# Rescheduling the layer-0 product sums and the layer-2 contraction in the TensorE stream of a hand-synchronised three-layer CIN kernel

A Trainium2 kernel in raw Bass, reviewed for correctness before it was run.

## The reference

~~~python
import numpy as np
import jax
import jax.numpy as jnp
def _softmax(x, axis=-1):
    return jax.nn.softmax(x, axis=axis)
def _gelu(x):
    return jax.nn.gelu(x, approximate=True)
def _silu(x):
    return jax.nn.silu(x)
def _sigmoid(x):
    return jax.nn.sigmoid(x)
def _layernorm(x, axis=-1, eps=1e-5):
    m = jnp.mean(x, axis=axis, keepdims=True)
    v = jnp.var(x, axis=axis, keepdims=True)
    return (x - m) / jnp.sqrt(v + eps)
def _scatter_add(tgt, idx, src, axis=0):
    return tgt.at[idx].add(src)
def _segment_sum(src, seg, n):
    return jax.ops.segment_sum(src, seg, n)
kernel_name = 'mk_rec_standalone_d1_rec_c916c6'
def setup_inputs(seed: int = 0):
    np.random.seed(seed)
    _w = jnp.asarray
    def _rec_inputs():
        import jax
        import jax.numpy as jnp
        _rk = jax.random.key(seed)
        r_embedded_features = -0.000611745 + 1.00059 * jax.random.normal(jax.random.fold_in(_rk, 1), (1024, 39, 16), jnp.float32)
        return r_embedded_features
    r_embedded_features = _rec_inputs()
    def _L0_rec_setup():
        import jax, jax.numpy as jnp
        import numpy as np
        B, F0, D = (4096, 39, 16)
        CIN = [128, 128, 128]
        def _cin_layer(X0, Xi, W, b):
            H = W.shape[0]
            F0_, Fi = (X0.shape[1], Xi.shape[1])
            Wr = W.reshape(H, F0_, Fi)
            return jnp.einsum('hjk,bjd,bkd->bhd', Wr, X0, Xi) + b[None, :, None]
        key = jax.random.key(seed)
        ks = jax.random.split(key, 4)
        x = jax.random.normal(ks[0], (B, F0, D), dtype=jnp.float32)
        fields = [F0] + CIN
        inp = {'embedded_features': x}
        for i in range(len(CIN)):
            cin = F0 * fields[i]
            cout = fields[i + 1]
            kw = jax.random.fold_in(ks[1], i)
            inp[f'W{i}'] = jax.random.normal(kw, (cout, cin), dtype=jnp.float32) / np.sqrt(cin)
            inp[f'b{i}'] = jnp.zeros((cout,), dtype=jnp.float32)
        return inp
    _L0_rec_all = _L0_rec_setup()
    _L0_rec_in = {k: v for k, v in _L0_rec_all.items() if k in ('W0', 'b0', 'W1', 'b1', 'W2', 'b2', )}
    del _L0_rec_all
    return {
        "r_embedded_features": r_embedded_features,
        "L0_rec_W0": _L0_rec_in["W0"],
        "L0_rec_b0": _L0_rec_in["b0"],
        "L0_rec_W1": _L0_rec_in["W1"],
        "L0_rec_b1": _L0_rec_in["b1"],
        "L0_rec_W2": _L0_rec_in["W2"],
        "L0_rec_b2": _L0_rec_in["b2"],
    }
def reference(r_embedded_features, L0_rec_W0, L0_rec_b0, L0_rec_W1, L0_rec_b1, L0_rec_W2, L0_rec_b2):
    import jax
    import jax.numpy as jnp
    def _L0_rec_ref(embedded_features, W0, b0, W1, b1, W2, b2):
        import jax, jax.numpy as jnp
        import numpy as np
        B, F0, D = (4096, 39, 16)
        CIN = [128, 128, 128]
        def _cin_layer(X0, Xi, W, b):
            H = W.shape[0]
            F0_, Fi = (X0.shape[1], Xi.shape[1])
            Wr = W.reshape(H, F0_, Fi)
            return jnp.einsum('hjk,bjd,bkd->bhd', Wr, X0, Xi) + b[None, :, None]
        X0 = embedded_features
        Ws = [(W0, b0), (W1, b1), (W2, b2)]
        Xi = X0
        res = []
        for W, b in Ws:
            Xi = _cin_layer(X0, Xi, W, b)
            res.append(Xi.sum(axis=2))
        return jnp.concatenate(res, axis=1)
    y = _L0_rec_ref(r_embedded_features, L0_rec_W0, L0_rec_b0, L0_rec_W1, L0_rec_b1, L0_rec_W2, L0_rec_b2)
    return y
_drawn_inputs = setup_inputs
def setup_inputs(seed=0):
    import zlib
    import numpy as np
    out = dict(_drawn_inputs(seed))
    spreads = {'L0_rec_b0': (0.0, 0.1), 'L0_rec_b1': (0.0, 0.1), 'L0_rec_b2': (0.0, 0.1)}
    factors = {}
    for name, (base, spread) in spreads.items():
        noise = np.random.default_rng([zlib.crc32(name.encode()), seed]).standard_normal(out[name].shape)
        drawn = base * np.exp(spread * noise) if base else spread * noise
        out[name] = jnp.asarray(drawn.astype(out[name].dtype))
    for name, factor in factors.items():
        out[name] = (out[name] * factor).astype(out[name].dtype)
    return out
~~~

## The kernel before

This version deadlocked:

~~~text
DeadlockException: Deadlock detected!
simulate(): machine quiescent with 27 timeline(s) still parked — deadlock:
  core 0 I-2098: parked on SemWait { wait: SyncWait { sync_type: semaphore, id: 128, ant_name: Some("s_z"), wait_mode: sem_ge_reg, wait_value: None, wait_reg: Some("Activation_tmp_2095") }, receive_overhead_ns: 4 }
  core 0 I-3264: parked on SemWait { wait: SyncWait { sync_type: semaphore, id: 149, ant_name: Some("s_r"), wait_mode: sem_ge_reg, wait_value: None, wait_reg: Some("DVE_tmp_3260") }, receive_overhead_ns: 11 }
  core 0 I-4807: parked on SemWait { wait: SyncWait { sync_type: semaphore, id: 140, ant_name: Some("s_act"), wait_mode: sem_ge_reg, wait_value: None, wait_reg: Some("Pool_tmp_4803") }, receive_overhead_ns: 8 }
  core 0 I-5527: parked on SemWait { wait: SyncWait { sync_type: semaphore, id: 134, ant_name: Some("s_out0"), wait_mode: sem_ge_reg, wait_value: None, wait_reg: Some("SP_tmp_171") }, receive_overhead_ns: 0 }
  core 0 I-703: parked on DeviceAcquire { device: Engine { engine: PE, component: WAIT_STAGE }, role: OTHER, parts: DeviceParts { mask: 65535, mode: 0 } }
  core 0 I-703: parked on SemWait { wait: SyncWait { sync_type: semaphore, id: 139, ant_name: Some("s_dve"), wait_mode: sem_ge_reg, wait_value: None, wait_reg: Some("PE_tmp_700") }, receive_overhead_ns: 29 }
  core 0 I-704: parked on DeviceAcquire { device: Engine { engine: PE, component: WAIT_STAGE }, role: OTHER, parts: DeviceParts { mask: 65535, mode: 0 } }
[cut]
~~~

~~~python
from contextlib import ExitStack
import concourse.bass as bass
import numpy as np
from concourse import mybir
P = 128
BATCH, FIELDS, EMB = 1024, 39, 16
HID = 128
COLS = BATCH * EMB
TILE_B = P // EMB
STEP = 512
TILES = STEP // P
NSTEPS = COLS // STEP
PER_TRIP = 4
TRIPS = NSTEPS // PER_TRIP
TRIP_TILES = PER_TRIP * TILES
TRIP_B = TRIP_TILES * TILE_B
COPIES = P // FIELDS
ROWS = COPIES * FIELDS
EXTRA = P - ROWS
FULL = (FIELDS + 1) // 2 // COPIES
GROUPS = FULL + 1
FIRST_EXTRA = FULL * COPIES
def product_pairs():
    seen, tiles = set(), []
    for t in range(FULL):
        rows = [(k, (k + COPIES * t + c) % FIELDS) for c in range(COPIES) for k in range(FIELDS)]
        extra = [(k, (k + FIRST_EXTRA + t) % FIELDS) for k in range(EXTRA)]
        if FIRST_EXTRA + t > FIELDS - FIRST_EXTRA:
            extra = [None] * EXTRA
        tiles.append(rows + extra)
        seen.update(frozenset(pair) for pair in tiles[-1] if pair)
    return tiles, [(k, j) for k in range(FIELDS) for j in range(k, FIELDS) if frozenset((k, j)) not in seen]
FULL_PAIRS, LEFT = product_pairs()
NL, LOW_ROW = len(LEFT), 64
LAST_ROWS = 3 * NL
LAST_PAIRS = LEFT + LEFT[:LOW_ROW - NL] + LEFT + LEFT[LOW_ROW - NL:]
CJ = 4
CHUNKS = -(-FIELDS // CJ)
JX = FIELDS + 1
ACT_CHUNKS = tuple(range(0, CHUNKS, 2))
DVE_CHUNKS = tuple(range(1, CHUNKS, 2))
NA = len(ACT_CHUNKS)
ND = sum(min(CJ, FIELDS - CJ * c) for c in DVE_CHUNKS)
BANKS = 4
FORM_AT = [4 * g for g in range(GROUPS)]
ROUND_AT = [r + 1 for r in FORM_AT]
LOW_AT = [r + 2 for r in FORM_AT]
SUM_AT = [r + 6 for r in FORM_AT]
X1_AT = SUM_AT[-1] + 2
OUT0_AT = X1_AT + 5
SPLIT_AT, PAIR_AT, SAVE_AT = 6, 4, 6
R_FROM, R_CHUNKS = CHUNKS + 9, 10
F32 = mybir.dt.float32
F32R = mybir.dt.float32r
ALU = mybir.AluOpType
ACT = mybir.ActivationFunctionType
AX_X = mybir.AxisListType.X
def fields_of(c):
    return slice(CJ * c, min(CJ * c + CJ, FIELDS))
def own_chunk(chunks, at):
    return min(t * CHUNKS + c for t in range(TILES) for c in chunks if t * CHUNKS + c >= at)
def act_through(tile, c):
    return NA * (tile + 1) + ACT_CHUNKS.index(c) + 1
def dve_through(tile, c):
    return ND * (tile + 1) + sum(fields_of(k).stop - fields_of(k).start for k in DVE_CHUNKS if k <= c)
def cin_kernel(nc, x_twice, x_rep, x_last, x_row, w0a, w0b, w1, w2, b0, b1, b2, out):
    with ExitStack() as ctx:
        def sb(name, shape, dt=F32):
            return ctx.enter_context(nc.sbuf_tensor(name, shape, dt))
        def psum(name, shape):
            return ctx.enter_context(nc.psum_tensor(name, shape, F32))
        def sem(name):
            return ctx.enter_context(nc.semaphore(name))
        y = [psum(f"y{b}", [P, CJ, HID]) for b in range(BANKS)]
        z = psum("z", [P, STEP])
        x1_ps = psum("x1_ps", [P, STEP])
        pair_ps = psum("pair_ps", [P, TILE_B, JX])
        r_ps = psum("r_ps", [P, TRIP_B])
        w0_a = sb("w0_a", [P, GROUPS, HID])
        w0_b = sb("w0_b", [P, GROUPS, HID])
        w0_h = sb("w0_h", [P, GROUPS, HID], F32R)
        w0_l = sb("w0_l", [P, GROUPS, HID], F32R)
        w1_h = sb("w1_h", [P, FIELDS, HID], F32R)
        w1_l = sb("w1_l", [P, FIELDS, HID], F32R)
        w2_s = sb("w2_s", [P, FIELDS, HID])
        b0_s = sb("b0_s", [P, 1])
        b0_16 = sb("b0_16", [P, 1])
        b1_row = sb("b1_row", [P, HID])
        b2_s = sb("b2_s", [P, 1])
        b2_16 = sb("b2_16", [P, 1])
        xs = [sb(f"xs{p}", [P, FULL, STEP]) for p in range(2)]
        xr = [sb(f"xr{p}", [P, STEP]) for p in range(2)]
        xl = [sb(f"xl{p}", [LAST_ROWS, 2, STEP]) for p in range(2)]
        xn = [sb(f"xn{p}", [P, TILES, JX]) for p in range(2)]
        xn_h = [sb(f"xn_h{p}", [P, TILES, JX], F32R) for p in range(2)]
        xn_l = [sb(f"xn_l{p}", [P, TILES, JX], F32R) for p in range(2)]
        diag_h = [sb(f"diag_h{p}", [P, TILES, TILE_B, JX], F32R) for p in range(2)]
        diag_l = [sb(f"diag_l{p}", [P, TILES, TILE_B, JX], F32R) for p in range(2)]
        x1_h = [sb(f"x1_h{p}", [P, STEP], F32R) for p in range(2)]
        x1_l = [sb(f"x1_l{p}", [P, STEP], F32R) for p in range(2)]
        z_h = [sb(f"z_h{p}", [P, STEP], F32R) for p in range(2)]
        z_l = [sb(f"z_l{p}", [P, STEP], F32R) for p in range(2)]
        acc_d = [sb(f"acc_d{p}", [P, 2, HID]) for p in range(2)]
        acc_a = [sb(f"acc_a{p}", [P, CJ, HID]) for p in range(2)]
        prod = [sb(f"prod{p}", [P, CJ, HID]) for p in range(NA - 1)]
        x2 = [sb(f"x2_{p}", [P, HID]) for p in range(2)]
        x2_h = [sb(f"x2_h{p}", [P, HID], F32R) for p in range(2)]
        x2_l = [sb(f"x2_l{p}", [P, HID], F32R) for p in range(2)]
        pair = sb("pair", [P, JX, TRIP_B])
        w1_f = pair[:, 0:FIELDS, :]
        out0 = sb("out0", [P, BATCH + STEP // EMB])
        out1 = sb("out1", [P, TRIP_B + BATCH])
        out2 = sb("out2", [P, TRIP_B + BATCH])
        s_w0_in = sem("s_w0_in")
        s_consts = sem("s_consts")
        s_w1 = [sem(f"s_w1_{q}") for q in range(CHUNKS)]
        s_w2 = sem("s_w2")
        s_first = [sem(f"s_first{q}") for q in range(2)]
        s_x = [sem(f"s_x{p}") for p in range(2)]
        s_xn = [sem(f"s_xn{p}") for p in range(2)]
        s_diag = [sem(f"s_diag{p}") for p in range(2)]
        s_clear = sem("s_clear")
        s_w0 = sem("s_w0")
        s_w0h = sem("s_w0h")
        s_w0l = sem("s_w0l")
        s_w1h = sem("s_w1h")
        s_w1l = sem("s_w1l")
        s_ones = sem("s_ones")
        s_z = sem("s_z")
        s_zh = sem("s_zh")
        s_zl = sem("s_zl")
        s_sum0 = sem("s_sum0")
        s_x1h = sem("s_x1h")
        s_x1l = sem("s_x1l")
        s_out0 = sem("s_out0")
        s_y = [sem(f"s_y{b}") for b in range(BANKS)]
        s_dve = sem("s_dve")
        s_act = sem("s_act")
        s_chain = sem("s_chain")
        s_x2 = sem("s_x2")
        s_x2h = sem("s_x2h")
        s_x2l = sem("s_x2l")
        s_xnh = sem("s_xnh")
        s_xnl = sem("s_xnl")
        s_pair = sem("s_pair")
        s_pair_sb = sem("s_pair_sb")
        s_r = sem("s_r")
        s_out1 = sem("s_out1")
        s_out2 = sem("s_out2")
        s_last = sem("s_last")
        s_store = sem("s_store")
        block = ctx.enter_context(nc.Block())
        z_first = [z[:, :], y[0][:, :, :].rearrange("p j h -> p (j h)")]
        LOW_AFTER = 2
        CHAIN = NA + 1
        XCOLS = x_twice.shape[1]
        X_LOADS, DIAG_LOADS = 16 * (COPIES + 3), 16 * 2 * TILE_B
        FIRST_TILES = 2
        def filled(i, q):
            return PER_TRIP * TILES * CHUNKS // BANKS * i + q // BANKS + 1
        @block.sync
        def _(sp):
            def load_shifted(g, par, start, stop, done):
                cols = bass.ds(g * STEP, STEP)
                for c in range(COPIES + 1):
                    n, shift, each = ((FIELDS, COPIES * start + c, COPIES) if c < COPIES else
                                      (EXTRA, FIRST_EXTRA + start, 1))
                    rows = x_twice[shift:shift + n, cols]
                    src = bass.AP(tensor=rows.tensor, offset=rows.offset,
                                  ap=[[XCOLS, n], [each * XCOLS, stop - start], [1, STEP]])
                    sp.dma_start(xs[par][c * FIELDS:c * FIELDS + n, start:stop, :], src).then_inc(done, 16)
            def load_plain(g, par, done):
                sp.dma_start(xr[par][:, :], x_rep[:, bass.ds(g * STEP, STEP)]).then_inc(done, 16)
            def load_last(g, par, done):
                sp.dma_start(xl[par][:, :, :], x_last[:, :, bass.ds(g * STEP, STEP)]).then_inc(done, 16)
            def load_x(g, par):
                load_shifted(g, par, 0, FULL, s_x[par])
                load_plain(g, par, s_x[par])
                load_last(g, par, s_x[par])
            def load_xn(g, par):
                sp.dma_start(xn[par][:, :, :], x_row[bass.ds(g * P, P), :, :]).then_inc(s_xn[par], 16)
            def place_diag(g, par):
                sp.wait_ge(s_xnl, g + 1)
                for diag, parts in ((diag_h, xn_h), (diag_l, xn_l)):
                    for b in range(TILE_B):
                        rows = slice(b * EMB, (b + 1) * EMB)
                        sp.dma_start(diag[par][rows, :, b, :].bitcast(F32),
                                     parts[par][rows, :, :].bitcast(F32)).then_inc(s_diag[par], 16)
            for dst, src in ((w0_a, w0a), (w0_b, w0b)):
                sp.dma_start(dst[:, :, :].rearrange("p g m -> p (g m)"), src).then_inc(s_w0_in, 16)
            load_plain(0, 0, s_first[0])
            load_shifted(0, 0, 0, FIRST_TILES, s_first[0])
            load_shifted(0, 0, FIRST_TILES, FULL, s_first[1])
            load_last(0, 0, s_first[1])
            sp.dma_start(b0_s[:, :], b0.rearrange("(h o) -> h o", o=1)).then_inc(s_consts, 16)
            sp.dma_start(b2_s[:, :], b2.rearrange("(h o) -> h o", o=1)).then_inc(s_consts, 16)
            sp.dma_start(b1_row[:, :], b1.rearrange("(o h) -> o h", o=1).to_broadcast([P, HID])).then_inc(s_consts, 16)
            load_xn(0, 0)
            w1_v = w1.rearrange("k (j h) -> k j h", h=HID)
            for q in range(CHUNKS):
                sp.dma_start(w1_f[:, fields_of(q), :], w1_v[:, fields_of(q), :]).then_inc(s_w1[q], 16)
            load_x(1, 1)
            sp.dma_start(w2_s[:, :, :].rearrange("p j h -> p (j h)"), w2).then_inc(s_w2, 16)
            sp.wait_ge(s_clear, 4)
            place_diag(0, 0)
            with sp.Fori(0, TRIPS) as i:
                for a in range(PER_TRIP):
                    g, par = PER_TRIP * i + a + 1, (a + 1) % 2
                    sp.wait_ge(s_out0, g + 1)
                    load_x(g + 1, 1 - par)
                    sp.wait_ge(s_dve, TILES * ND * (g - 1) + ND)
                    sp.wait_ge(s_act, TILES * NA * (g - 1) + NA)
                    load_xn(g, par)
                    place_diag(g, par)
            sp.wait_ge(s_x[(NSTEPS + 1) % 2], X_LOADS * (NSTEPS // 2 + 1))
            sp.wait_ge(s_diag[NSTEPS % 2], DIAG_LOADS * (NSTEPS // 2 + 1))
            sp.wait_ge(s_last, 1)
            sp.dma_start(out[0], out0[:, 0:BATCH]).then_inc(s_store, 16)
            sp.wait_ge(s_out1, TRIPS + 1)
            sp.dma_start(out[1], out1[:, TRIP_B:]).then_inc(s_store, 16)
            sp.wait_ge(s_out2, TRIPS + 2)
            sp.dma_start(out[2], out2[:, TRIP_B:]).then_inc(s_store, 16)
            sp.wait_ge(s_store, 48)
        @block.tensor
        def _(pe):
            def split_matmul(out_, w_h, w_l, m_h, m_l, start, stop):
                pe.matmul(out_, w_h, m_h, start=start, stop=False)
                pe.matmul(out_, w_h, m_l, start=False, stop=False)
                return pe.matmul(out_, w_l, m_h, start=False, stop=stop)
            def sum_products(g, odd, t):
                par = (odd + t) % 2
                pe.wait_ge(s_zl, GROUPS * g + t + 1)
                if t == 0 and not isinstance(g, int):
                    pe.wait_ge(s_out0, g + 1)
                if t < FULL:
                    split_matmul(x1_ps[:, :], w0_h[:, t, :], w0_l[:, t, :], z_h[par][:, :], z_l[par][:, :],
                                 t == 0, False).then_inc(s_sum0, 1)
                else:
                    pe.matmul(x1_ps[:, :], w0_l[0:LAST_ROWS, t, :], z_h[par][0:LAST_ROWS, :],
                              start=False, stop=True).then_inc(s_sum0, 1)
            def layer1(i, a, t, c):
                q = (a * TILES + t) * CHUNKS + c
                bank = q % BANKS
                tile, before = TRIP_TILES * i + (q - BANKS) // CHUNKS, (q - BANKS) % CHUNKS
                if before in ACT_CHUNKS:
                    pe.wait_ge(s_act, act_through(tile, before))
                else:
                    pe.wait_ge(s_dve, dve_through(tile, before))
                js, cols = fields_of(c), slice(t * P, t * P + P)
                split_matmul(y[bank][:, 0:js.stop - js.start, :], x1_h[a % 2][:, cols], x1_l[a % 2][:, cols],
                             w1_h[:, js, :], w1_l[:, js, :], True, True).then_inc(s_y[bank], 1)
            def pair_sums(tile, u):
                pe.wait_ge(s_x2l, tile + 3)
                pe.wait_ge(s_pair_sb, tile + 3)
                par, t = u // TILES % 2, u % TILES
                split_matmul(pair_ps[:, :, :], x2_h[u % 2][:, :], x2_l[u % 2][:, :],
                             diag_h[par][:, t, :, :], diag_l[par][:, t, :, :], True, True).then_inc(s_pair, 1)
            def layer2(i, js):
                if js.start == 0:
                    pe.wait_ge(s_pair_sb, TRIP_TILES * i + 3)
                    pe.wait_ge(s_out2, i + 1)
                    pe.wait_ge(s_w2, 16)
                for j in range(js.start, js.stop):
                    last = pe.matmul(r_ps[:, :], w2_s[:, j, :], pair[:, j, :],
                                     start=(j == 0), stop=(j == FIELDS - 1))
                if js.stop == FIELDS:
                    last.then_inc(s_r, 1)
            pe.wait_ge(s_w0h, 1)
            pe.wait_ge(s_w0l, 1)
            for t in range(GROUPS):
                if t == FULL:
                    pe.wait_ge(s_w0h, 3)
                sum_products(0, 0, t)
            pe.wait_ge(s_clear, 5)
            with pe.Fori(0, TRIPS) as i:
                for a in range(PER_TRIP):
                    g = PER_TRIP * i + a + 1
                    pe.wait_ge(s_x1l, g)
                    for t in range(TILES):
                        u = a * TILES + t
                        for c in range(CHUNKS):
                            r = t * CHUNKS + c
                            if r in SUM_AT:
                                sum_products(g, a + 1, SUM_AT.index(r))
                            if c == PAIR_AT:
                                if t == 2:
                                    pe.wait_ge(s_diag[a % 2], DIAG_LOADS * (PER_TRIP // 2 * i + a // 2 + 1))
                                pair_sums(TRIP_TILES * i + u - 2, (u - 2) % TRIP_TILES)
                            n = u * CHUNKS + c - R_FROM
                            if 0 <= n < R_CHUNKS:
                                layer2(i, slice(n * FIELDS // R_CHUNKS, (n + 1) * FIELDS // R_CHUNKS))
                            if u == 0:
                                pe.wait_ge(s_w1l, c + 1)
                            layer1(i, a, t, c)
            pair_sums(TRIPS * TRIP_TILES - 2, TRIP_TILES - 2)
            pair_sums(TRIPS * TRIP_TILES - 1, TRIP_TILES - 1)
            layer2(TRIPS, slice(0, FIELDS))
        @block.scalar
        def _(act):
            def round_z(g, odd, t, z=z[:, :]):
                par = (odd + t) % 2
                act.wait_ge(s_z, GROUPS * g + t + 1)
                if not isinstance(g, int) or t > 1:
                    act.wait_ge(s_sum0, GROUPS * g + t - 1)
                rows = slice(0, P if t < FULL else LAST_ROWS)
                act.activation(z_h[par][rows, :], z[rows, :], ACT.Copy).then_inc(s_zh, 1)
            def round_x1(g, par):
                act.wait_ge(s_sum0, GROUPS * g + GROUPS)
                act.activation(x1_h[par][:, :], x1_ps[:, :], ACT.Identity, bias=b0_s[:, 0:1]).then_inc(s_x1h, 1)
            def weigh(i, a, t, c):
                q = (a * TILES + t) * CHUNKS + c
                bank = q % BANKS
                tile = TRIP_TILES * i + a * TILES + t
                k = ACT_CHUNKS.index(c)
                if k == 0:
                    act.wait_ge(s_x2, tile + 1)
                    dst = acc_a[t % 2]
                else:
                    act.wait_ge(s_chain, CHAIN * tile + k)
                    dst = prod[k - 1]
                act.wait_ge(s_y[bank], filled(i, q))
                for s in range(CJ):
                    last = act.activation(dst[:, s, :], y[bank][:, s, :], ACT.Copy,
                                          scale=xn[a % 2][:, t, CJ * c + s:CJ * c + s + 1])
                last.then_inc(s_act, 1)
            def round_x2(tile, par):
                act.wait_ge(s_x2, tile + 3)
                act.activation(x2_h[par][:, :], x2[par][:, :], ACT.Copy).then_inc(s_x2h, 1)
            def round_xn(g, par, loads):
                act.wait_ge(s_xn[par], loads)
                act.activation(xn_h[par][:, :, :], xn[par][:, :, :], ACT.Copy).then_inc(s_xnh, 1)
            def save_pair(tile, u):
                act.wait_ge(s_pair, tile + 3)
                act.activation(pair[:, :, TILE_B * u:TILE_B * u + TILE_B],
                               pair_ps[:, :, :].rearrange("k b j -> k j b"), ACT.Copy).then_inc(s_pair_sb, 1)
            def round_w1(q):
                act.wait_ge(s_w1[q], 16)
                act.activation(w1_h[:, fields_of(q), :], w1_f[:, fields_of(q), :], ACT.Copy).then_inc(s_w1h, 1)
            act.wait_ge(s_w0, 1)
            act.activation(w0_h[:, :, :], w0_a[:, :, :], ACT.Copy).then_inc(s_w0h, 1)
            act.activation(prod[-1][:, 0, 0:2], w0_a[:, 0, 0:2], ACT.Copy).then_inc(s_act, NA)
            act.activation(prod[-1][:, 1, 0:2], w0_a[:, 0, 0:2], ACT.Copy).then_inc(s_pair_sb, 1)
            for t in range(GROUPS):
                round_z(0, 0, t, z_first[t % 2])
                if t == 0:
                    act.wait_ge(s_w0l, 1)
                    for rows in (slice(0, NL), slice(LOW_ROW, LOW_ROW + NL)):
                        act.activation(w0_l[rows, FULL, :], w0_a[rows, FULL, :], ACT.Copy).then_inc(s_w0h, 1)
                if t >= FIRST_TILES:
                    round_w1(t - FIRST_TILES)
            act.wait_ge(s_consts, 3 * 16)
            round_x1(0, 0)
            round_xn(0, 0, 16)
            for q in range(GROUPS - FIRST_TILES, CHUNKS):
                round_w1(q)
            with act.Fori(0, TRIPS) as i:
                for a in range(PER_TRIP):
                    g = PER_TRIP * i + a + 1
                    act.wait_ge(s_xn[a % 2], 16 * (PER_TRIP // 2 * i + a // 2) + 16)
                    for t in range(TILES):
                        u = a * TILES + t
                        for c in ACT_CHUNKS:
                            r = t * CHUNKS + c
                            for k in range(GROUPS):
                                if r == own_chunk(ACT_CHUNKS, ROUND_AT[k]):
                                    round_z(g, a + 1, k)
                            if r == own_chunk(ACT_CHUNKS, X1_AT):
                                round_x1(g, (a + 1) % 2)
                            if c == SPLIT_AT:
                                round_x2(TRIP_TILES * i + u - 1, (u - 1) % 2)
                            if (t, c) == (2, 0):
                                round_xn(g, (a + 1) % 2, 16 * (PER_TRIP // 2 * i + (a + 1) // 2 + 1))
                            if c == SAVE_AT:
                                if u == 0:
                                    act.wait_ge(s_w1l, CHUNKS)
                                    act.wait_ge(s_ones, 1)
                                if u == 2:
                                    act.wait_ge(s_out1, i + 1)
                                save_pair(TRIP_TILES * i + u - 2, (u - 2) % TRIP_TILES)
                            weigh(i, a, t, c)
            round_x2(TRIPS * TRIP_TILES - 1, 1)
            save_pair(TRIPS * TRIP_TILES - 2, TRIP_TILES - 2)
            save_pair(TRIPS * TRIP_TILES - 1, TRIP_TILES - 1)
        @block.vector
        def _(dve):
            def form_z(g, par, t, z=z[:, :]):
                if t < FULL:
                    step = dve.tensor_tensor(z, xs[par][:, t, :], xr[par][:, :], ALU.mult)
                else:
                    step = dve.tensor_tensor(z[0:LAST_ROWS, :], xl[par][:, 0, :], xl[par][:, 1, :], ALU.mult)
                step.then_inc(s_z, 1)
            def low_z(g, odd, t, z=z[:, :]):
                par = (odd + t) % 2
                dve.wait_ge(s_zh, GROUPS * g + t + 1)
                if t < FULL:
                    rows, low = slice(0, P), z_l[par]
                else:
                    rows, low = slice(LOW_ROW, LOW_ROW + NL), z_h[par]
                dve.tensor_tensor(low[rows, :], z[rows, :], z_h[par][rows, :].bitcast(F32),
                                  ALU.subtract).then_inc(s_zl, 1)
            def low_x1(g, par):
                dve.wait_ge(s_x1h, g + 1)
                dve.scalar_tensor_tensor(out=x1_l[par][:, :], in0=x1_ps[:, :], scalar=b0_s[:, 0:1],
                                         in1=x1_h[par][:, :].bitcast(F32), op0=ALU.add,
                                         op1=ALU.subtract).then_inc(s_x1l, 1)
            def sum_out0(g):
                dve.tensor_reduce(out0[:, bass.ds(g * (STEP // EMB), STEP // EMB)],
                                  x1_ps[:, :].rearrange("h (b d) -> h b d", d=EMB), AX_X,
                                  ALU.add).then_inc(s_out0, 1)
            def low_xn(par):
                dve.tensor_tensor(xn_l[par][:, :, :], xn[par][:, :, :], xn_h[par][:, :, :].bitcast(F32),
                                  ALU.subtract).then_inc(s_xnl, 1)
            def weigh(i, a, t, c):
                q = (a * TILES + t) * CHUNKS + c
                bank = q % BANKS
                tile = TRIP_TILES * i + a * TILES + t
                done = dve_through(tile - 1, DVE_CHUNKS[-1])
                for s in range(fields_of(c).stop - fields_of(c).start):
                    x = xn[a % 2][:, t, CJ * c + s:CJ * c + s + 1]
                    f = CJ * DVE_CHUNKS.index(c) + s
                    acc = acc_d[t % 2][:, f % 2, :]
                    if f == 0:
                        dve.wait_ge(s_x2, tile + 1)
                    if s == 0:
                        dve.wait_ge(s_y[bank], filled(i, q))
                    if f > 1:
                        dve.wait_ge(s_dve, done + f - 1)
                    if f == 1:
                        step = dve.tensor_scalar(acc, y[bank][:, s, :], x, None, ALU.mult)
                    else:
                        step = dve.scalar_tensor_tensor(out=acc, in0=y[bank][:, s, :], scalar=x,
                                                        in1=acc if f else b1_row[:, :],
                                                        op0=ALU.mult, op1=ALU.add)
                    step.then_inc(s_dve, 1)
            def save_out1(i):
                dve.wait_ge(s_pair_sb, TRIP_TILES * i + 3)
                dve.tensor_scalar(out1[:, bass.ds(i * TRIP_B, TRIP_B)], pair[:, FIELDS, :], 1.0, None,
                                  ALU.mult).then_inc(s_out1, 1)
            def save_out2(i):
                dve.wait_ge(s_r, i + 1)
                dve.tensor_scalar(out2[:, bass.ds(i * TRIP_B, TRIP_B)], r_ps[:, :], b2_16[:, 0:1], None,
                                  ALU.add).then_inc(s_out2, 1)
            dve.memset(pair[:, FIELDS, :], 0.0).then_inc(s_ones, 1)
            dve.wait_ge(s_w0_in, 2 * 16)
            dve.tensor_tensor(w0_a[:, :, :], w0_a[:, :, :], w0_b[:, :, :], ALU.add).then_inc(s_w0, 1)
            dve.wait_ge(s_w0h, 1)
            dve.tensor_tensor(w0_l[:, :, :], w0_a[:, :, :], w0_h[:, :, :].bitcast(F32),
                              ALU.subtract).then_inc(s_w0l, 1)
            dve.wait_ge(s_first[0], 16 * (COPIES + 2))
            form_z(0, 0, 0, z_first[0])
            for t in range(GROUPS):
                if t + 1 < GROUPS:
                    if t + 1 == FIRST_TILES:
                        dve.wait_ge(s_first[1], 16 * (COPIES + 2))
                    if t > 0:
                        dve.wait_ge(s_zl, t)
                    form_z(0, 0, t + 1, z_first[(t + 1) % 2])
                if t > 1:
                    dve.wait_ge(s_sum0, t - 1)
                low_z(0, 0, t, z_first[t % 2])
            dve.wait_ge(s_consts, 3 * 16)
            dve.tensor_scalar(b0_16[:, :], b0_s[:, :], float(EMB), None, ALU.mult).then_inc(s_out0, 1)
            dve.tensor_scalar(b2_16[:, :], b2_s[:, :], float(EMB), None, ALU.mult).then_inc(s_out2, 1)
            low_x1(0, 0)
            dve.wait_ge(s_xnh, 1)
            low_xn(0)
            sum_out0(0)
            dve.memset(acc_d[1][:, 0, 0:2], 0.0).then_inc(s_dve, ND)
            dve.wait_ge(s_out2, 1)
            with dve.Fori(0, TRIPS) as i:
                for a in range(PER_TRIP):
                    g, par = PER_TRIP * i + a + 1, (a + 1) % 2
                    dve.wait_ge(s_xn[a % 2], 16 * (PER_TRIP // 2 * i + a // 2) + 16)
                    for t in range(TILES):
                        u = a * TILES + t
                        for c in DVE_CHUNKS:
                            r = t * CHUNKS + c
                            for k in range(GROUPS):
                                if r == own_chunk(DVE_CHUNKS, LOW_AT[k]):
                                    low_z(g, a + 1, k)
                            for k in range(GROUPS):
                                if r == own_chunk(DVE_CHUNKS, FORM_AT[k]):
                                    if k == 0:
                                        dve.wait_ge(s_x[par], X_LOADS * (PER_TRIP // 2 * i + a // 2 + 1))
                                    dve.wait_ge(s_zl, GROUPS * g + k)
                                    form_z(g, par, k)
                            if r == own_chunk(DVE_CHUNKS, X1_AT + 1):
                                low_x1(g, par)
                            if r == own_chunk(DVE_CHUNKS, OUT0_AT):
                                sum_out0(g)
                            if (t, c) == (2, 3):
                                dve.wait_ge(s_xnh, g + 1)
                                low_xn(par)
                            if (u, c) == (1, 7):
                                save_out1(i)
                            if (u, c) == (2, 3):
                                save_out2(i)
                            weigh(i, a, t, c)
            dve.wait_ge(s_out0, NSTEPS + 2)
            dve.tensor_scalar(out0[:, 0:BATCH], out0[:, 0:BATCH], b0_16[:, 0:1], None, ALU.add).then_inc(s_last, 1)
            save_out1(TRIPS)
            save_out2(TRIPS)
        @block.gpsimd
        def _(pool):
            def add(out_, in0, in1, done):
                pool.wait_ge(s_chain, done)
                return pool.tensor_tensor(out_, in0, in1, ALU.add)
            def low_x2(tile, par):
                pool.wait_ge(s_x2h, tile + 2)
                pool.tensor_tensor(x2_l[par][:, :], x2[par][:, :], x2_h[par][:, :].bitcast(F32),
                                   ALU.subtract).then_inc(s_x2l, 1)
            for diag in diag_h + diag_l:
                pool.memset(diag[:, :, :, :].bitcast(F32), 0.0).then_inc(s_clear, 1)
            pool.memset(x2[1][:, :], 0.0).then_inc(s_x2, 2)
            pool.memset(x2_h[0][:, :].bitcast(F32), 0.0).then_inc(s_clear, 1)
            pool.memset(x2_l[0][:, :].bitcast(F32), 0.0).then_inc(s_x2l, 1)
            pool.memset(acc_a[1][:, 0, 0:2], 0.0).then_inc(s_chain, CHAIN)
            for q in range(CHUNKS):
                pool.wait_ge(s_w1h, q + 1)
                pool.tensor_tensor(w1_l[:, fields_of(q), :], w1_f[:, fields_of(q), :],
                                   w1_h[:, fields_of(q), :].bitcast(F32), ALU.subtract).then_inc(s_w1l, 1)
            with pool.Fori(0, TRIPS) as i:
                for u in range(TRIP_TILES):
                    tile, par = TRIP_TILES * i + u, u % 2
                    whole, half = acc_a[par][:, :, :], acc_a[par][:, 0:2, :]
                    chained = CHAIN * (tile + 1)
                    for k in range(NA - 1):
                        pool.wait_ge(s_act, act_through(tile, ACT_CHUNKS[k + 1]))
                        add(whole, whole, prod[k][:, :, :], chained + k).then_inc(s_chain, 1)
                        if k == LOW_AFTER:
                            low_x2(tile - 1, 1 - par)
                    add(half, half, acc_a[par][:, 2:4, :], chained + NA - 1).then_inc(s_chain, 1)
                    pool.wait_ge(s_dve, dve_through(tile, DVE_CHUNKS[-1]))
                    add(half, half, acc_d[par][:, :, :], chained + NA).then_inc(s_chain, 1)
                    add(x2[par][:, :], acc_a[par][:, 0, :], acc_a[par][:, 1, :],
                        chained + CHAIN).then_inc(s_x2, 1)
            low_x2(TRIPS * TRIP_TILES - 1, 1)
def kernel(r_embedded_features, L0_rec_W0, L0_rec_b0, L0_rec_W1, L0_rec_b1, L0_rec_W2, L0_rec_b2):
    import concourse.bacc as bacc
    from concourse.bass_utils import run_bass_kernel_spmd
    x = np.asarray(r_embedded_features)
    f32 = x.dtype
    padded = COLS + 2 * STEP
    columns = np.zeros((FIELDS, padded), f32)
    columns[:, :COLS] = x.transpose(1, 0, 2).reshape(FIELDS, COLS)
    x_twice = np.concatenate([columns, columns])
    x_rep = np.concatenate([columns] * COPIES + [columns[:EXTRA]])
    x_last = np.stack([columns[[k for k, _ in LAST_PAIRS]], columns[[j for _, j in LAST_PAIRS]]], axis=1)
    x_row = np.zeros((NSTEPS + 1, P, TILES, JX), f32)
    x_row[:NSTEPS, :, :, :FIELDS] = x.transpose(0, 2, 1).reshape(NSTEPS, TILES, P, FIELDS).transpose(0, 2, 1, 3)
    x_row[:, :, :, FIELDS] = 1.0
    w0 = np.asarray(L0_rec_W0).reshape(HID, FIELDS, FIELDS)
    w0a = np.zeros((P, GROUPS, HID), f32)
    w0b = np.zeros((P, GROUPS, HID), f32)
    for t, pairs in enumerate(FULL_PAIRS + [LAST_PAIRS]):
        for row, pair in enumerate(pairs):
            if pair is not None:
                k, j = pair
                w0a[row, t] = w0[:, k, j]
                if j != k:
                    w0b[row, t] = w0[:, j, k]
    def by_k(w):
        return w.reshape(HID, FIELDS, HID).transpose(2, 1, 0).reshape(HID, FIELDS * HID)
    given = {
        "x_twice": x_twice, "x_rep": x_rep, "x_last": x_last, "x_row": x_row.reshape((NSTEPS + 1) * P, TILES, JX),
        "w0a": w0a.reshape(P, -1), "w0b": w0b.reshape(P, -1),
        "w1": by_k(np.asarray(L0_rec_W1)), "w2": by_k(np.asarray(L0_rec_W2)),
        "b0": np.asarray(L0_rec_b0), "b1": np.asarray(L0_rec_b1), "b2": np.asarray(L0_rec_b2),
    }
    given = {name: np.ascontiguousarray(a) for name, a in given.items()}
    nc = bacc.Bacc("TRN2", target_bir_lowering=False, num_devices=1)
    aps = [nc.dram_tensor(name, a.shape, mybir.dt.from_np(a.dtype), kind="ExternalInput").ap()
           for name, a in given.items()]
    out = nc.dram_tensor("out", (3, HID, BATCH), F32, kind="ExternalOutput").ap()
    cin_kernel(nc, *aps, out)
    got = run_bass_kernel_spmd(nc, [given], core_ids=[0]).results[0]["out"]
    return got.transpose(2, 0, 1).reshape(BATCH, 3 * HID)
~~~

## The change

The kernel computes three CIN layers with five engine programs tied together by counting semaphores, and the work of neighbouring steps is interleaved at fixed chunk positions. This change pulls TensorE's layer-0 sums one chunk earlier. It also starts the layer-2 contraction one chunk earlier and spreads it over six chunks instead of ten. The contraction of the previous trip should then be complete by the chunk where VectorE collects `r_ps`, and before the `pair` buffer is refilled.

~~~diff
--- before.py
+++ after.py
@@ -44,13 +44,13 @@
 BANKS = 4
 FORM_AT = [4 * g for g in range(GROUPS)]
 ROUND_AT = [r + 1 for r in FORM_AT]
 LOW_AT = [r + 2 for r in FORM_AT]
-SUM_AT = [r + 6 for r in FORM_AT]
+SUM_AT = [r + 5 for r in FORM_AT]
 X1_AT = SUM_AT[-1] + 2
 OUT0_AT = X1_AT + 5
 SPLIT_AT, PAIR_AT, SAVE_AT = 6, 4, 6
-R_FROM, R_CHUNKS = CHUNKS + 9, 10
+R_FROM, R_CHUNKS = CHUNKS + 8, 6
 F32 = mybir.dt.float32
 F32R = mybir.dt.float32r
 ALU = mybir.AluOpType
 ACT = mybir.ActivationFunctionType
~~~

## The check

The check is the build for the chip, then a run in the instruction-level simulator with its race detector on. The run must end, and the outputs must be finite and agree with the reference within bounds. The ways it can end:

A. it passes
B. a data race: two accesses to the same memory (SBUF, PSUM or DRAM) that nothing orders, a PSUM bank conflict among them
C. a semaphore race: a wait that different increments can meet, or an increment or clear that is not ordered with a wait and can change what the wait sees
D. deadlock or hang: instructions wait on each other for ever, whether the build finds the cycle, the simulator stops, or the run times out
E. NaN or inf turns up in an output or on the way
F. wrong values: finite, but they differ from the reference by more than the check allows
G. a read of memory that was never written or still holds another tile's data, or an access out of bounds
H. the build refuses the kernel: no space, an operand or instruction that the hardware rules do not allow, or a check of the builder such as low-precision accumulation
I. the chip stops the program with an error

## The review, before the run

Let q = 10u + c be the chunk position in a trip and r = 10t + c the position in a step. ACT owns the even positions and DVE the odd ones.

**Old cycle.** `save_out2(i)` runs on DVE at (2,3), q=23, before `weigh`. It waits on `s_r`, which used to be incremented at q=28. `layer1` at q=27 needs bank 23 drained by DVE, so PE stopped at 27. The parked `s_dve` and `s_r` waits match this.

**New layer 2.** `R_FROM=18, R_CHUNKS=6` puts the slices at q=18..23. The bounds n*39//6 are 0, 6, 13, 19, 26, 32, 39, so all 39 fields are covered. There is one `start`, one `stop` and one `s_r` increment per trip.
- The last slice precedes `layer1(23)`. To get there PE needs only bank 18 drained, by ACT, while DVE has already finished 21.
- The first slice waits for `s_pair_sb >= 16i+3`, supplied by ACT's save at q=16. That save needs `pair_sums` at q=14.
- `s_out2 >= i+1` comes from the previous trip, or from the `b2_16` increment when i=0.

**`pair` reuse.** This is the place that deserves the least trust, because no semaphore names it directly. ACT overwrites columns 0:8 at u=2, c=6, after `act.wait_ge(s_pair, tile + 3)`. The matching `pair_sums` is at q=24, after the last layer-2 matmul at q=23. The Trainium skill's TensorE page says matmuls complete in program order, so `s_pair` covers those reads. With the old range ending at 28 it did not. `save_out1` is covered by `s_out1`. The Pool reads of the aliased `w1_f` are covered by `s_w1l`.

**Moved sums.** `SUM_AT` is now 5, 9, …, 29, that is 4k+5. For each k, the form is on DVE at 4k+1, the round on ACT at 4k+2 and the low part on DVE at 4k+3. Each sum therefore needs only lower positions.
- At r=23 `low_z(5)` precedes `save_out2`, so sum 5 at r=25 is not held by it.
- `round_z` waits for `s_sum0 >= 7g+t-1`. That is the sum two products earlier, the last user of the same `z_h` parity. Seven is odd and the parity follows g, so this also holds across steps.
- `x1_ps` restarts only after `s_out0 >= g+1`, which is `sum_out0(g-1)`.

**x1.** `X1_AT=31` still lands on ACT 32 and DVE 33, and `OUT0_AT=36` still lands on DVE 37. `round_x1` waits for the seventh sum at PE 29. PE order then covers the previous step's reads of that `x1_h` parity.

**Y banks.** `filled` is 40i + q//4 + 1. The initial `s_act=5` and `s_dve=19` cover the negative indices of the first four chunks.

**Pool.** There are six `s_chain` increments per tile plus six initial ones. The reuse of `prod`, `acc_a` and `acc_d` is guarded by `s_chain` and `s_x2`, and that of `x2` by `s_x2h` and `s_chain`. `round_x2` follows the save that proves the older `pair_sums` complete.

**DMA.**
- 96 per `load_x` and 256 per `place_diag` match the waits.
- The totals at the end are 17 of each on the waited parity.
- `diag` is overwritten only after `s_xnl` at r=23. That follows ACT's save at r=16, which proves the last old-parity pair sum.
- `xn` is reloaded after the `s_dve` and `s_act` totals of step g-2.
- Padding covers column 34*512 and row block 32.

**Tail.** `s_pair_sb` reaches 131, `s_out1` 9, `s_out2` 10 and `s_out0` 34, all as waited.

**PSUM.** Eight banks are used. `r_ps`, `x1_ps` and `pair_ps` each have their own, so interleaved groups cannot clear each other's accumulation bits, a hazard the skill's PSUM page describes for shared banks.

**Uninitialised reads.** The trip-0 contraction reads `pair` holding w1 plus zero columns 112:128, which is finite. Its result goes to the discarded first 128 columns of `out2`.

**Numerics.** NL=34 gives 102 rows in the last group. The high and low parts are all present, layer 2 is plain fp32, and the arithmetic is unchanged.

Chances: A 87%, B 4%, C 2%, D 3%, E 0.5%, F 2%, G 0.5%, H 0.5%, I 0.5%.

Forecast: A

## The result

The version passed the check.

## Why

**The old cycle decides the main point.** With q = 10u + c inside a trip, VectorE's order at q=23 is `low_z`, `low_xn`, `save_out2(i)` and then `weigh`. `save_out2` begins with `dve.wait_ge(s_r, i + 1)`. TensorE's order in the old kernel was `layer1` at q=27, then the last layer-2 slice at q=28 with `last.then_inc(s_r, 1)`.

`layer1` at q=27 refills the bank used at q=23, so it needs the `s_dve` increments of `weigh` at q=23. VectorE was held in front of that `weigh` by `s_r`, and TensorE stood in front of the `s_r` increment. The tool shows both waits: `DVE_tmp_3260` on `s_r` and `PE_tmp_700` on `s_dve`. `s_r` has no increment before the loop, so by count the first trip already locks.

**Now the increment is early enough.** `R_FROM, R_CHUNKS = CHUNKS + 8, 6` puts the slices at q=18 to 23. The last one comes before `layer1` at q=23. To reach it, TensorE has passed `layer1` at q=22, which needs only q=18 drained, by ScalarE.

By count the latest safe slice is q=27, because `layer2` stands before `layer1` within a chunk. The old schedule missed by one chunk and the new one has four in hand. Intermediate settings are not run.

**The first slice.** It waits for `s_pair_sb` at 16i+3, reached by the ScalarE save at q=16. That save needs `pair_sums` at q=14, already issued by TensorE. Starting earlier would not skip this wait, so a slip there would stall or lock rather than read old columns.

**Refilling `pair`.** ScalarE overwrites columns 0:8 at q=26. At least three orders cover the layer-2 reads; the first two are:
- `pair_sums` at q=24 follows the last slice in TensorE order, and the save waits on `s_pair`.
- `s_r` releases `save_out2` on VectorE at q=23. `form_z` for group 6 follows at q=25 and raises `s_z`. `round_z` for group 6 waits on it at q=26, in front of `save_pair` in ScalarE's code.

The third is ScalarE's own `s_y` wait in `weigh` at q=24, in front of the save: `layer1` at q=24 raises it, behind the last slice in TensorE order.

Moving `save_out2` behind `form_z` of group 6 would remove the second order. With slices running past `layer1` at q=24 as well, the overwrite would race with the reads (not run).

**`r_ps`.** The first matmul has `start=(j == 0)` after `pe.wait_ge(s_out2, i + 1)`. `s_out2` is raised to 1 before VectorE's loop and then once a trip, so the previous copy is finished. It is not the sole order: `layer1` at q=27 of the earlier trip waits on the `s_dve` increments of `weigh` at q=23, which come after that copy in VectorE's order.

**The moved sums.** Sum k now stands at 4k+5. `low_z` for it is on VectorE at 4k+3 and the round on ScalarE at 4k+2. Sum 5 at 25 needs `low_z` at 23, which is in front of `save_out2`. `x1_ps` restarts only after `pe.wait_ge(s_out0, g + 1)`. The dependent positions stay put: ScalarE 32, VectorE 33 and 37.

**Not settled.** The two edits were not run apart. By count the layer-2 move alone breaks the cycle and the sums at 4k+6 would also have been legal, but neither is run. Nothing shown measures whether either edit changes the speed.

## On a chip

A simulator pass leaves open the chip's real timing and the exact rounding of the `F32R` products, on which nothing shown gives a measurement. The Trainium skill's PSUM page says that overlapping engine accesses to one bank and quadrant raise an error on hardware. By the code, semaphores order the accesses of different engines to each of the `y` banks, `z`, `x1_ps`, `pair_ps` and `r_ps`.

## The review in hindsight

The forecast was right. The deciding step was to place `save_out2` at q=23, the old `s_r` increment at q=28 and the blocked `layer1` at q=27, then to show that the new last slice precedes `layer1(23)`.

One statement was weaker than the code. The review calls `pair` reuse the least trusted place "because no semaphore names it directly", and says of `s_pair`: "With the old range ending at 28 it did not." The remark is true of `s_pair` alone. But `s_r` marks the end of the layer-2 reads and already reaches ScalarE through `save_out2`, `form_z` of group 6 and `round_z` of group 6, all in front of the save. The old schedule would therefore have been ordered there too, had it not locked. The old run fits this: ScalarE is parked on `s_z`.

The review also did not work out the margin. It could have stated that q=27 is the last position that avoids the cycle by count.

## What to carry to other kernels

When work is moved along hand-scheduled engine streams, write each wait and each increment at its position, including the order inside one position. Then check that the increment's engine can reach it without anything the waiter does later. A bank ring of four makes each producer depend on the consumer four chunks back, so an increment five chunks past the consumer's wait closed a cycle here. For buffer reuse, follow semaphores through other engines' program order before concluding that nothing orders two accesses.
